# A change to a kernel

A Trainium2 kernel in raw Bass. Each change is traced through the code before it is run; then its result is given, and at the end why.

## The inputs

From the reference program:

~~~python
kernel_name = 'mk_macaron_d1_jaxref_r8_1c05da'
_drawn_inputs = setup_inputs
def setup_inputs(seed: int=0):
    np.random.seed(seed)
    _w = jnp.asarray
    def _L0_attn_setup():
        import jax, jax.numpy as jnp
        import numpy as np
        LR = 0.001
        def _mlp(params, h):
            W1, b1, W2, b2 = params
            return jax.nn.silu(h @ W1 + b1) @ W2 + b2
        key = jax.random.key(seed)
        ks = jax.random.split(key, 6)
        B, S, D = (8, 256, 128)
        sc = 1.0 / np.sqrt(D)
        x = jax.random.normal(ks[0], (B, S, D), dtype=jnp.float32)
        W_Q = jax.random.normal(ks[1], (D, D), dtype=jnp.float32) * sc
        W_KV = jax.random.normal(ks[2], (D, 2 * D), dtype=jnp.float32) * sc
        W1 = jax.random.normal(ks[3], (D, D), dtype=jnp.float32) * sc
        b1 = jnp.zeros((D,), dtype=jnp.float32)
        W2 = jax.random.normal(ks[4], (D, D), dtype=jnp.float32) * sc
        b2 = jnp.zeros((D,), dtype=jnp.float32)
        return {'x': x, 'W_Q': W_Q, 'W_KV': W_KV, 'W1': W1, 'b1': b1, 'W2': W2, 'b2': b2}
    _L0_attn_in = _L0_attn_setup()
    def _L0_ffn_setup():
        import jax, jax.numpy as jnp
        import numpy as np
        TOP_K = 2
        def _mlp(x, w_fc, w_proj):
            return jnp.square(jax.nn.relu(x @ w_fc.T)) @ w_proj.T
        key = jax.random.key(seed)
        ks = jax.random.split(key, 6)
        B, S, D, E = (4, 256, 128, 8)
        d_ff = 4 * D
        x = jax.random.normal(ks[0], (B, S, D), dtype=jnp.float32)
        router_w = jax.random.normal(ks[1], (E, D), dtype=jnp.float32) * 0.02
        w_fc = jax.random.normal(ks[2], (E, d_ff, D), dtype=jnp.float32) * 0.02
        w_proj = jax.random.normal(ks[3], (E, D, d_ff), dtype=jnp.float32) * 0.02
        shared_fc = jax.random.normal(ks[4], (d_ff, D), dtype=jnp.float32) * 0.02
        shared_proj = jax.random.normal(ks[5], (D, d_ff), dtype=jnp.float32) * 0.02
        return {'x': x, 'router_w': router_w, 'w_fc': w_fc, 'w_proj': w_proj, 'shared_fc': shared_fc, 'shared_proj': shared_proj}
    _L0_ffn_in = _L0_ffn_setup()
    _d = {'L0_attn_x': _L0_attn_in['x'], 'L0_attn_W_Q': _L0_attn_in['W_Q'], 'L0_attn_W_KV': _L0_attn_in['W_KV'], 'L0_attn_W1': _L0_attn_in['W1'], 'L0_attn_b1': _L0_attn_in['b1'], 'L0_attn_W2': _L0_attn_in['W2'], 'L0_attn_b2': _L0_attn_in['b2'], 'L0_ffn_router_w': _L0_ffn_in['router_w'], 'L0_ffn_w_fc': _L0_ffn_in['w_fc'], 'L0_ffn_w_proj': _L0_ffn_in['w_proj'], 'L0_ffn_shared_fc': _L0_ffn_in['shared_fc'], 'L0_ffn_shared_proj': _L0_ffn_in['shared_proj']}
    _x0 = _d['L0_attn_x']
    _d['L0_attn_x'] = jax.random.normal(jax.random.fold_in(jax.random.key(seed), 1), (2, 1024, 128), dtype=_x0.dtype)
    del _x0
    return _d
def setup_inputs(seed=0):
    import zlib
    import numpy as np
    out = dict(_drawn_inputs(seed))
    spreads = {'L0_attn_b1': (0.0, 0.1), 'L0_attn_b2': (0.0, 0.1)}
    factors = {'L0_attn_W_KV': 4.576,
     'L0_ffn_router_w': 3.979,
     'L0_ffn_w_fc': 3.785,
     'L0_ffn_w_proj': 3.454}
    for name, (base, spread) in spreads.items():
        noise = np.random.default_rng([zlib.crc32(name.encode()), seed]).standard_normal(out[name].shape)
        drawn = base * np.exp(spread * noise) if base else spread * noise
        out[name] = jnp.asarray(drawn.astype(out[name].dtype))
    for name, factor in factors.items():
        out[name] = (out[name] * factor).astype(out[name].dtype)
    return out
~~~

## The kernel

This version passes the check below. Parts that the changes do not touch are left out, as marked.

~~~python
from contextlib import ExitStack
import concourse.bass as bass
from concourse import mybir
ALU = mybir.AluOpType
ACT = mybir.ActivationFunctionType
AX = mybir.AxisListType
F32 = mybir.dt.float32
F32R = mybir.dt.float32r
I32 = mybir.dt.int32
U32 = mybir.dt.uint32
P = 128
B = 2
S = 1024
T = B * S
STEPS = P // B
NBLK = T // P
GRP = 4
NG = NBLK // GRP
COLS = GRP * P
E = 8
TOPK = 2
FJ = 4
NHID = (E + 1) * FJ
BUFS = 3
PAIR = 2
NPAIR = NBLK // PAIR
PCOLS = PAIR * P
PBUFS = 6
PBANKS = 2
PLAG = 5
ITERS = 7
COARSE = 3
PASSES = PAIR * ITERS
FIRST = 3
FILL = 5 * (PASSES - 4)
TOL = 3e-5
LR = 1e-3
GRAD = LR * 2.0 / (B * P)
EPS = 1e-5
def mk_macaron(nc, x, wq, wkv, w1, b1, w2, w2t, b2, router, experts, out):
    with ExitStack() as ctx:
        def sb(name, shape, dt=F32):
            return ctx.enter_context(nc.sbuf_tensor(name, shape, dt))
        def psum(name):
            return ctx.enter_context(nc.psum_tensor(name, [P, 512], F32))
        def sem(name):
            return ctx.enter_context(nc.semaphore(name))
        bank = [psum(f"bank{i}") for i in range(8)]
# ... lines 49 to 62 left out
        ident = sb("ident", [P, P])
# ... lines 64 to 98 left out
        kk = stage[:, 3 * T:4 * T].rearrange("p (b d) -> p b d", d=P)
# ... lines 100 to 103 left out
        a_t = sb("a_t", [P, P])
        a_rows = sb("a_rows", [P, P])
        aa = sb("aa", [P, P])
        e_t = sb("e_t", [P, P])
        a_r, a_rows_r, aa_r, e_r, ee_r = (sb(n, [P, P], F32R) for n in ("a_r", "a_rows_r", "aa_r", "e_r", "ee_r"))
        w1_r, w2_r, w2t_r, k_r, kk_r = (sb(n, [P, P], F32R) for n in ("w1_r", "w2_r", "w2t_r", "k_r", "kk_r"))
        ed_rows_r = sb("ed_rows_r", [P, 2, 2, P], F32R)
        ed_rows = sb("ed_rows", [P, 3, 2, P])
        th = sb("th", [P, P])
        slope_rows = sb("slope_rows", [P, P])
        b1_half = sb("b1_half", [P, 1])
        ee = sb("ee", [P, P])
        slope_u = sb("slope_u", [P, P])
        slope = sb("slope", [P, P])
# ... lines 118 to 172 left out
        kk_done = sem("kk_done")
        krows_copied = sem("krows_copied")
        kcol_done = sem("kcol_done")
        kcopy_done = sem("kcopy_done")
        vcol_done = sem("vcol_done")
        kT_done = sem("kT_done")
        know_done = sem("know_done")
        round_act = sem("round_act")
        round_dve = sem("round_dve")
        vnow_done = sem("vnow_done")
        h_done = sem("h_done")
        a_done = sem("a_done")
        y_done = sem("y_done")
        aT_done = sem("aT_done")
        arows_done = sem("arows_done")
        aa_mm_done = sem("aa_mm_done")
        aa_done = sem("aa_done")
        e_done = sem("e_done")
        ee_mm_done = sem("ee_mm_done")
        ee_done = sem("ee_done")
        th_done = sem("th_done")
        slope_step = sem("slope_step")
        slopeT_done = sem("slopeT_done")
        sloperows_done = sem("sloperows_done")
        eT_done = sem("eT_done")
        erows_done = sem("erows_done")
        half_done = sem("half_done")
        slope_done = sem("slope_done")
        da_done = sem("da_done")
        d_done = sem("d_done")
        upd_done = sem("upd_done")
        params_done = sem("params_done")
        gap_done = sem("gap_done")
        gap_step = sem("gap_step")
        s_step = sem("s_step")
        s_eT = sem("s_eT")
# ... lines 209 to 232 left out
        def dve_link(dve, ins, at):
            at[0] += 1
            ins.then_inc(dve_step, 1)
            dve.wait_ge(dve_step, at[0])
        def silu_rest(dst, pre, bias, gate):
            return nc.vector.scalar_tensor_tensor(dst, pre, bias, gate, ALU.add, ALU.mult)
        def col(block):
            return bass.ds(block * P, P)
        def rsqrt(dve, at, n):
            X, Y, Z = rs_x[:, 0:n], rs_y[:, 0:n], rs_t[:, 0:n]
            dve_link(dve, nc.vector.tensor_scalar(Z.bitcast(I32), X.bitcast(I32), 1, None, ALU.logical_shift_right), at)
            dve_link(dve, nc.vector.tensor_scalar(Y.bitcast(I32), Z.bitcast(I32), -1.0, float(0x5F3759DF),
                                                  ALU.mult, ALU.add), at)
            for _ in range(3):
                dve_link(dve, nc.vector.tensor_tensor(Z, X, Y, ALU.mult), at)
                dve_link(dve, nc.vector.scalar_tensor_tensor(Z, Z, -0.5, Y, ALU.mult, ALU.mult), at)
                dve_link(dve, nc.vector.scalar_tensor_tensor(Y, Z, 1.5, Y, ALU.add, ALU.mult), at)
        def norm_stats(dve, at, g):
            for b in range(g * GRP, (g + 1) * GRP):
                last = nc.vector.bn_stats(stats[:, b, :], res[:, b, :])
            at[0] += 1
            last.then_inc(dve_step, 1)
            return at[0]
        def norm_moments(dve, at, g, stats_there):
            dve.wait_ge(dve_step, stats_there)
            for b in range(g * GRP, (g + 1) * GRP):
                last = nc.vector.bn_aggr(mv[:, b, :], stats[:, b, :])
            at[0] += 1
            last.then_inc(dve_step, 1)
        def normalise(dve, at):
            dve.wait_ge(dve_step, at[0])
            dve_link(dve, nc.vector.tensor_scalar(rs_x[:, 0:NBLK], mv[:, :, 1], EPS, None, ALU.add), at)
            rsqrt(dve, at, NBLK)
            for b in range(NBLK):
                nc.vector.tensor_scalar(ln[:, b, :], res[:, b, :], mv[:, b, 0:1], rs_y[:, b:b + 1],
                                        ALU.subtract, ALU.mult).then_inc(ln_done, 1)
        def route(dve, at, f):
            n3 = [P, NBLK, E]
# ... lines 271 to 274 left out
            nc.vector.tensor_tensor(logits[:], logits[:], stat1[:].unsqueeze(2).to_broadcast(n3),
                                    ALU.subtract).then_inc(shifted_done, 1)
            dve.wait_ge(exp_done, f + 1)
            dve_link(dve, nc.vector.tensor_reduce(stat1[:], probs[:], AX.X, ALU.add), at)
# ... lines 279 to 304 left out
        def add_out_rows(dve, u, g):
            dve.wait_ge(out_rows_done, u + 2)
            r = res[:].rearrange("p b d -> p (b d)")[:, bass.ds(g * COLS, COLS)]
            return nc.vector.tensor_tensor(r, r, bank[5][:], ALU.add).then_inc(res_done, 1)
        def split_matmul(out_ap, w_h, w_l, x_h, x_l, start, stop):
            nc.tensor.matmul(out_ap, w_h, x_h, start=start, stop=False)
            nc.tensor.matmul(out_ap, w_h, x_l, start=False, stop=False)
            return nc.tensor.matmul(out_ap, w_l, x_h, start=False, stop=stop)
        def weight_parts(m, which):
            k, j = divmod(m, FJ)
            return (w[:, k, which, j * P:(j + 1) * P] for w in (w_hi, w_lo))
        def load_params(eng, done):
            for dst, src in ((w1_sb, w1), (w2_sb, w2), (w2t_sb, w2t), (b1_sb, b1.rearrange("(p a) -> p a", a=1)),
                             (b2_sb, b2.rearrange("(p a) -> p a", a=1))):
                eng.dma_start(dst[:], src).then_inc(done, 16)
# ... lines 320 to 335 left out
        def ffn_groups(eng, group):
            group(0, True, False)
            with eng.Fori(1, NG - 1) as g:
                group(g, False, False)
            group(NG - 1, False, True)
        def xs_buf(k):
            return {E: 2, E + 1: 0}.get(k, k % 2)
        def pe_ffn_group(pe, g, first, last):
            n0 = g * NHID
            def scaled_transposes(k):
                pe.wait_ge(xs_done, g * (E + 1) + (k + 1))
                for b in range(GRP):
                    last_one = nc.tensor.transpose(bank[4][:, b * P:(b + 1) * P], xs[:, k % 2 if k <= E else 0, b, :],
                                                   ident[:])
                last_one.then_inc(xsT_done, 1)
            def project(m):
                if m == 0:
                    pe.wait_ge(outT_copied, g + (NG + 1))
                pe.wait_ge(hi_done, n0 + (m + 1))
                pe.wait_ge(lo_odd_done if m % 2 else lo_even_done, g * (NHID // 2) + (m // 2 + 1))
                split_matmul(bank[3][:], *weight_parts(m % NHID, 1), hid_hi[:, m % BUFS, :], hid_lo[:, m % BUFS, :],
                             m == 0, m % NHID == NHID - 1).then_inc(out_mm_done, 1)
# ... lines 358 to 376 left out
        def pe_out_rows(pe, u, cols=out_t[:]):
            pe.wait_ge(outT_copied, u + 2)
            pe.wait_ge(res_done, u + 1)
            for b in range(GRP):
                last = nc.tensor.transpose(bank[5][:, b * P:(b + 1) * P], cols[:, b * P:(b + 1) * P], ident[:])
            last.then_inc(out_rows_done, 1)
        def act_ffn(act, f):
            def split_weights(experts):
                for k in experts:
                    act.wait_ge(w_in[k], 16)
                    nc.scalar.copy(w_hi[:, k].rearrange("p a n -> p (a n)"),
                                   stage[:, k * W:(k + 1) * W]).then_inc(w_hi_done, 1)
            if f == 0:
                split_weights(range(5))
            for g in range(NG):
                n = f * NG + g
                act.wait_ge(lnT_done, n + 1)
                nc.scalar.copy(ln_t[:, g * COLS:(g + 1) * COLS], bank[g % 2][:]).then_inc(lnT_copied, 1)
            if f == 0:
                split_weights(range(5, E + 1))
# ... lines 397 to 401 left out
        def act_ffn_group(act, g, first, last):
            n0 = g * NHID
            def transposed(k):
                act.wait_ge(xsT_done, g * (E + 1) + (k + 1 + 2))
                nc.scalar.copy(xs_hi[:, xs_buf(k), :], bank[4][:]).then_inc(xsT_hi, 1)
            def squared(m):
                act.wait_ge(relu_done, n0 + (m + 1 + BUFS))
                act.wait_ge(out_mm_done, n0 + (m + 1))
                nc.scalar.activation(hid_hi[:, m % BUFS, :], relu[:, m % BUFS, :], ACT.Square).then_inc(hi_done, 1)
            def output(g):
                act.wait_ge(out_mm_done, g * NHID + (NHID + BUFS))
                act.wait_ge(out_rows_done, g + (NG + 1))
                nc.scalar.mul(out_t[:], bank[3][:], 0.5).then_inc(outT_copied, 1)
# ... lines 415 to 432 left out
        def fill(s):
            order = []
            for m in range(NHID + PLAG):
                order += [("hid", m)] * (m < NHID) + [("out", m - PLAG)]
            s, slots = s - FIRST, FILL - FIRST
            mine = order[len(order) * s // slots:len(order) * (s + 1) // slots] if 0 <= s < slots else []
            return [(kind, m) for kind, m in mine if m >= 0]
        def hidden_of(slots):
            return [m for s in slots for kind, m in fill(s) if kind == "hid"]
        def pe_fill(pe, n, slots, first=False):
            def scaled_transposes(k):
                pe.wait_ge(p_xs_done, n * (E + 1) + (k + 1))
                for b in range(PAIR):
                    last = nc.tensor.transpose(bank[7][:, b * P:(b + 1) * P], xs[:, k % 2, b, :], ident[:])
                last.then_inc(p_xsT_done, 1)
# ... lines 448 to 474 left out
            def transposed(k):
                act.wait_ge(p_xsT_done, n * (E + 1) + (k + 1 + 2))
                nc.scalar.copy(xs_hi[:, k % 2, 0:PCOLS], bank[7][:, 0:PCOLS]).then_inc(p_xsT_hi, 1)
            def squared(m):
                act.wait_ge(p_relu_done, n * NHID + (m + 1 + PBANKS))
                act.wait_ge(p_out_mm_done, n * NHID + (m + 1))
                nc.scalar.activation(hi_p[:, m % PBUFS, :], relu_p[:, m % PBUFS, :],
                                     ACT.Square).then_inc(p_hi_done, 1)
# ... lines 483 to 497 left out
            def rest_of_transposed(k):
                dve.wait_ge(p_xsT_hi, n * (E + 1) + (k + 1))
                nc.vector.tensor_tensor(xs_lo[:, k % 2, 0:PCOLS], bank[7][:, 0:PCOLS],
                                        xs_hi[:, k % 2, 0:PCOLS].bitcast(F32), ALU.subtract).then_inc(p_xsT_lo, 1)
# ... lines 502 to 511 left out
        def pool_pair(pool, n):
            def scale(k):
                pool.wait_ge(p_xsT_done, n * (E + 1) + (k + 1 + (k == 0)))
                nc.gpsimd.tensor_tensor(xs[:, k % 2, 0:PAIR], ln[:, bass.ds(n * PAIR, PAIR), :],
                                        root[:, bass.ds(n * PAIR, PAIR), k:k + 1].to_broadcast([P, PAIR, P]),
                                        ALU.mult).then_inc(p_xs_done, 1)
            for k in range(3):
                scale(k)
            for m in range(NHID):
# ... lines 521 to 528 left out
                nc.gpsimd.tensor_tensor(lo_p[:, m % PBUFS, :], sq_p[:, m % PBUFS, :],
                                        hi_p[:, m % PBUFS, :].bitcast(F32), ALU.subtract).then_inc(p_lo_done, 1)
        def act_next(act, n, part):
            cols = bass.ds(n * PCOLS, PCOLS)
            if part == "out":
                act.wait_ge(p_out_mm_done, n * NHID + (NHID + PBUFS))
                nc.scalar.mul(out_t[:, 0:PCOLS], bank[6][:, 0:PCOLS], 0.5).then_inc(p_outT_copied, 1)
            elif part == "ln":
                act.wait_ge(ln1T_done, n + 1)
                nc.scalar.copy(ln_t[:, cols], bank[7][:, 0:PCOLS]).then_inc(ln1T_copied, 1)
            elif part == "k":
                act.wait_ge(kv_mm_done, 2 * n + 1)
                nc.scalar.copy(k_new[:], bank[4][:, 0:PCOLS]).then_inc(kcol_done, 1)
            elif part == "k_rows":
                nc.scalar.copy(k_rows[:, bass.ds(n * PAIR, PAIR), :].rearrange("p b d -> p (b d)"),
                               bank[6][:, 0:PCOLS]).then_inc(krows_copied, 1)
        def pe_next(pe, n, part):
# ... lines 546 to 555 left out
            elif part in ("k", "v"):
                pe.wait_ge(ln1T_copied, n + 1)
                which = "kv".index(part)
                nc.tensor.matmul(bank[4 + which][:, 0:PCOLS], wkv_sb[:, which * P:(which + 1) * P],
                                 ln_t[:, bass.ds(n * PCOLS, PCOLS)], start=True, stop=True).then_inc(kv_mm_done, 1)
            elif part == "kk":
                pe.wait_ge(p_outT_copied, n + 2)
                pe.wait_ge(kcol_done, n + 1)
                for b in range(PAIR):
                    last = nc.tensor.transpose(bank[6][:, b * P:(b + 1) * P], k_new[:, b * P:(b + 1) * P], ident[:])
                last.then_inc(kT_done, 1)
                for b in range(PAIR):
                    last = nc.tensor.matmul(bank[4][:, b * P:(b + 1) * P], k_new[:, b * P:(b + 1) * P],
                                            k_new[:, b * P:(b + 1) * P], start=True, stop=True)
                last.then_inc(kk_mm_done, 1)
        NORM_STEPS = 15
        PARAMS_AHEAD = 4
        def dve_next(dve, n, part):
            X, Y, Z = rs_x[:, 0:PAIR], rs_y[:, 0:PAIR], rs_t[:, 0:PAIR]
            at = {"res": 0, "stats": 1, "aggr": 2, "seed": 3, "newton0": 6, "newton1": 9, "newton2": 12}
            def link(ins):
                step[0] += 1
                ins.then_inc(p_norm_step, 1)
                dve.wait_ge(p_norm_step, n * NORM_STEPS + step[0])
            step = [at.get(part, 0)]
            if part == "res":
                dve.wait_ge(p_out_rows_done, n + 1)
                rows = res[:].rearrange("p b d -> p (b d)")[:, bass.ds(n * PCOLS, PCOLS)]
                link(nc.vector.tensor_tensor(rows, rows, bank[7][:, 0:PCOLS], ALU.add))
            elif part == "stats":
                for b in range(PAIR):
                    last = nc.vector.bn_stats(stats[:, b, :], res[:, bass.ds(n * PAIR + b, 1), :]
                                              .rearrange("p a d -> p (a d)"))
                link(last)
            elif part == "aggr":
                for b in range(PAIR):
                    last = nc.vector.bn_aggr(mv[:, b, :], stats[:, b, :])
                link(last)
            elif part == "seed":
                link(nc.vector.tensor_scalar(X, mv[:, 0:PAIR, 1], EPS, None, ALU.add))
                link(nc.vector.tensor_scalar(Z.bitcast(I32), X.bitcast(I32), 1, None, ALU.logical_shift_right))
                link(nc.vector.tensor_scalar(Y.bitcast(I32), Z.bitcast(I32), -1.0, float(0x5F3759DF),
                                             ALU.mult, ALU.add))
            elif part.startswith("newton"):
                link(nc.vector.tensor_tensor(Z, X, Y, ALU.mult))
                link(nc.vector.scalar_tensor_tensor(Z, Z, -0.5, Y, ALU.mult, ALU.mult))
                link(nc.vector.scalar_tensor_tensor(Y, Z, 1.5, Y, ALU.add, ALU.mult))
            elif part == "ln":
                for b in range(PAIR):
                    last = nc.vector.tensor_scalar(ln1[:, b, :], res[:, bass.ds(n * PAIR + b, 1), :]
                                                   .rearrange("p a d -> p (a d)"), mv[:, b, 0:1], rs_y[:, b:b + 1],
                                                   ALU.subtract, ALU.mult)
                last.then_inc(ln1_done, 1)
            elif part == "v":
                dve.wait_ge(kv_mm_done, 2 * n + 2)
                nc.vector.tensor_copy(v_t[:, bass.ds(n * PCOLS, PCOLS)], bank[5][:, 0:PCOLS]).then_inc(vcol_done, 1)
            elif part == "k":
                dve.wait_ge(kcol_done, n + 1)
                nc.vector.tensor_copy(k_t[:, bass.ds(n * PCOLS, PCOLS)], k_new[:]).then_inc(kcopy_done, 1)
            elif part == "kk":
                dve.wait_ge(kk_mm_done, n + 1)
                nc.vector.scalar_tensor_tensor(
                    kk[:, bass.ds(n * PAIR, PAIR), :], bank[4][:, 0:PCOLS].rearrange("p (b d) -> p b d", d=P), 1.0,
                    nmask[:].rearrange("p b t -> p (b t)").unsqueeze(1).to_broadcast([P, PAIR, P]),
                    ALU.add, ALU.mult).then_inc(kk_done, 1)
        QY_BANK = (4, 6, 7, 0)
        def coarse(i):
            return 1 <= i <= COARSE
        def kind(full, rounded, i):
            return rounded if coarse(i) else full
        def buf(i):
            return 2 if i == ITERS - 1 else i % 2
        def mm(out_bank, lhs_t, rhs, start=True, stop=True):
            return nc.tensor.matmul(out_bank[:, 0:P], lhs_t, rhs, start=start, stop=stop)
        mask = nmask[:].rearrange("p b t -> p (b t)")
        W = 2 * FJ * P
# ... lines 632 to 654 left out
        def _(pool):
# ... lines 656 to 677 left out
            for k in range(E + 1):
                pool.wait_ge(w_hi_done, k + 1)
                nc.gpsimd.tensor_tensor(w_lo[:, k].rearrange("p a n -> p (a n)"), stage[:, k * W:(k + 1) * W],
                                        w_hi[:, k].rearrange("p a n -> p (a n)").bitcast(F32),
                                        ALU.subtract).then_inc(w_lo_done, 1)
            pool.wait_ge(root_done, 1)
            with pool.Fori(0, NPAIR) as n:
                pool_pair(pool, n)
            pool.wait_ge(root_done, 2)
            def ffn_group(g, first, last):
                def scale(k, g):
                    pool.wait_ge(xsT_done, g * (E + 1) + (k + 1 + (k == 0)))
                    nc.gpsimd.tensor_tensor(xs[:, k % 2], ln[:, bass.ds(g * GRP, GRP), :],
                                            root[:, bass.ds(g * GRP, GRP), k:k + 1].to_broadcast([P, GRP, P]),
                                            ALU.mult).then_inc(xs_done, 1)
# ... lines 693 to 695 left out
                for m in range(1, NHID, 2):
# ... lines 697 to 699 left out
                    nc.gpsimd.tensor_tensor(hid_lo[:, m % BUFS, :], sq[:, m % BUFS, :],
                                            hid_hi[:, m % BUFS, :].bitcast(F32),
                                            ALU.subtract).then_inc(lo_odd_done, 1)
                    k, j = divmod(m + 9, FJ)
                    if j == 0 and k <= E:
# ... lines 705 to 709 left out
        def _(act):
# ... lines 711 to 716 left out
            def scan_pair(b, n):
                def side(t, point):
                    if n is None:
                        u = t - 2
                        if point == "e" and u in range(T // PCOLS):
                            act.wait_ge(q_done, u + 1)
                            nc.scalar.copy(ln_t[:, u * PCOLS:(u + 1) * PCOLS],
                                           bank[4 + u % 2][:, 0:PCOLS]).then_inc(q_copied, 1)
                        return
                    act_fill(act, n, {"a": (), "rows": (5 * t - 1, 5 * t), "slope": (5 * t + 1,),
                                      "e": (5 * t + 2, 5 * t + 3)}[point])
                    for part in {(PASSES - 4, "a"): ("out",), (PASSES - 1, "a"): ("ln",),
                                 (PASSES - 1, "slope"): ("k",)}.get((t, point), ()):
                        act_next(act, n, part)
                for q in range(PAIR):
                    c = b * PAIR + q
                    for i in range(ITERS):
                        n1 = c * ITERS + (i + 1)
                        t = q * ITERS + i
                        act.wait_ge(h_done, n1)
                        nc.scalar.activation(kind(a_t, a_r, i)[:], bank[0][:, 0:P], ACT.Silu, bias=b1_sb[:]).then_inc(a_done, 1)
                        if i == 0:
                            act.wait_ge(half_done, c + 1)
                        nc.scalar.activation(th[:], bank[0][:, 0:P], ACT.Tanh, bias=b1_half[:],
                                             scale=0.5).then_inc(th_done, 1)
                        side(t, "a")
                        act.wait_ge(aT_done, n1)
                        nc.scalar.copy(kind(a_rows, a_rows_r, i)[:], bank[3][:, 0:P]).then_inc(arows_done, 1)
                        side(t, "rows")
                        if t == 0:
                            act.wait_ge(kT_done, b + 1)
                        act.wait_ge(slopeT_done, n1)
                        nc.scalar.copy(slope_rows[:], bank[3][:, P:2 * P]).then_inc(sloperows_done, 1)
                        if t == 0:
                            act_next(act, b, "k_rows")
                        side(t, "slope")
                        if i == 0:
                            act.wait_ge(krows_copied, b + 2)
                            act.wait_ge(upd_done, 5 * c + 1)
                        act.wait_ge(eT_done, n1)
                        if i in (1, ITERS - 1):
                            act.wait_ge(gap_step, 2 * c + 1 + (i > 1))
                        nc.scalar.copy(kind(ed_rows, ed_rows_r, i + 1)[:, buf(i), 0, :], bank[3][:, 2 * P:3 * P]).then_inc(erows_done, 1)
                        if i == 0:
                            nc.scalar.copy(krow_now[:], k_rows[:, bass.ds(c, 1), :].rearrange("p a d -> p (a d)"))\
                              .then_inc(know_done, 1)
                            nc.scalar.copy(w1_r[:], w1_sb[:]).then_inc(round_act, 1)
                            nc.scalar.copy(k_r[:], k_t[:, col(c)]).then_inc(round_act, 1)
                        side(t, "e")
            act_fill(act, 0, range(FILL))
# ... lines 767 to 776 left out
            with act.If(ok == 0):
                act.wait_ge(params_in, 16 * 12)
                with act.Fori(0, NBLK) as c:
# ... lines 780 to 782 left out
                    with act.Fori(0, STEPS) as t:
                        n1 = c * STEPS + t + 1
                        act.wait_ge(s_h, n1)
                        nc.scalar.activation(sg[:], bank[0][:, 0:P], ACT.Sigmoid, bias=b1_sb[:]).then_inc(s_sg, 1)
                        act.wait_ge(s_aT, n1)
                        nc.scalar.copy(a_rows[:], bank[5][:, 0:P]).then_inc(s_arows, 1)
                        act.wait_ge(s_slopeT, n1)
                        nc.scalar.copy(slope_rows[:], bank[7][:, 0:P]).then_inc(s_sloperows, 1)
                act.wait_ge(s_params, 5 * S + 1)
            for g in range(NG):
# ... lines 793 to 802 left out
        def _(dve):
# ... lines 804 to 809 left out
            def update(params, signal):
                for w, sums, count in params:
                    dve.wait_ge(upd_done if signal is params_done else s_upd, count)
                    nc.vector.tensor_tensor(w, w, sums, ALU.subtract).then_inc(signal, 1)
            def half_bias(c):
                dve.wait_ge(params_done, 5 * c + 1)
                nc.vector.tensor_scalar(b1_half[:], b1_sb[:], 0.5, None, ALU.mult).then_inc(half_done, 1)
            def targets(c):
                dve.wait_ge(params_done, 5 * c + 3)
                nc.vector.tensor_scalar(v_now[:], v_t[:, col(c)], b2_sb[:], GRAD, ALU.subtract,
                                        ALU.mult).then_inc(vnow_done, 1)
            def compare(u, parts):
                new, old = ed_rows[:, buf(ITERS - 1)], ed_rows[:, buf(ITERS - 2)]
                for part in parts:
                    if part == 0:
                        nc.vector.tensor_tensor(gap[:], new, old, ALU.subtract).then_inc(gap_step, 1)
                    elif part < 5:
                        k = part - 1
                        x = (new[:, 0], new[:, 1], gap[:, 0, :], gap[:, 1, :])[k]
                        dve.wait_ge(gap_step, 2 * u + 1)
                        ins = nc.vector.tensor_tensor_reduce(gap_sq[:, k, :], x, x, 1.0, 0.0, ALU.mult, ALU.add,
                                                             norms_now[:, k:k + 1])
                        if part == 4:
                            ins.then_inc(gap_step, 1)
                    elif part == 5:
                        dve.wait_ge(gap_step, 2 * u + 2)
                        nc.vector.tensor_tensor(norms[:], norms[:], norms_now[:], ALU.add).then_inc(gap_done, 1)
            def scan_pair(b, n):
                def side(t, point):
                    if n is None:
                        return
                    dve_fill(dve, n, {"start": (5 * t - 2,), "y": (), "d": (5 * t - 1, 5 * t),
                                      "ee": (5 * t + 1, 5 * t + 2)}[point])
                    for part in {(PASSES - 4, "ee"): ("res",), (PASSES - 3, "start"): ("stats",),
                                 (PASSES - 3, "d"): ("aggr",), (PASSES - 3, "ee"): ("seed", "newton0"),
                                 (PASSES - 2, "d"): ("newton1",),
                                 (PASSES - 2, "ee"): ("newton2", "ln"),
                                 (PASSES - 1, "ee"): ("v", "k")}.get((t, point), ()):
                        dve_next(dve, n, part)
                for q in range(PAIR):
                    c = b * PAIR + q
                    for i in range(ITERS):
                        n1 = c * ITERS + (i + 1)
                        t = q * ITERS + i
                        side(t, "start")
                        dve.wait_ge(a_done, n1)
                        dve.wait_ge(th_done, n1)
                        a_now = kind(a_t, a_r, i)[:].bitcast(F32)
                        nc.vector.scalar_tensor_tensor(slope_u[:], a_now, 1.0, th[:], ALU.subtract,
                                                       ALU.mult).then_inc(slope_step, 1)
                        dve.wait_ge(slope_step, n1)
                        nc.vector.scalar_tensor_tensor(slope[:], slope_u[:], 1.0, a_now, ALU.subtract,
                                                       ALU.subtract).then_inc(slope_done, 1)
                        side(t, "y")
                        if i == 0:
                            dve.wait_ge(vnow_done, c + 1)
                        dve.wait_ge(y_done, n1)
                        nc.vector.scalar_tensor_tensor(kind(e_t, e_r, i)[:], bank[1][:, 0:P], GRAD, v_now[:], ALU.mult,
                                                       ALU.subtract).then_inc(e_done, 1)
                        if i < ITERS - 1:
                            dve.wait_ge(aa_mm_done, c * (ITERS - 1) + (i + 1))
                            nc.vector.scalar_tensor_tensor(kind(aa, aa_r, i + 1)[:], bank[0][:, 0:P], 1.0, mask, ALU.add,
                                                           ALU.mult).then_inc(aa_done, 1)
                        if t == 0:
                            dve_next(dve, b, "kk")
                        side(t, "d")
                        dve.wait_ge(da_done, n1)
                        dve.wait_ge(sloperows_done, n1)
                        if i in (1, ITERS - 1):
                            dve.wait_ge(gap_step, 2 * c + 1 + (i > 1))
                        nc.vector.scalar_tensor_tensor(kind(ed_rows, ed_rows_r, i + 1)[:, buf(i), 1, :], bank[2][:, 0:P], -0.5, slope_rows[:],
                                                       ALU.mult, ALU.mult).then_inc(d_done, 1)
                        if i < ITERS - 1:
                            dve.wait_ge(ee_mm_done, c * (ITERS - 1) + (i + 1))
                            nc.vector.tensor_tensor(kind(ee, ee_r, i + 1)[:], bank[1][:, 0:P], mask, ALU.mult).then_inc(ee_done, 1)
                        if i == 0:
                            dve.wait_ge(params_done, 5 * c + 4)
                            if q == 0:
                                dve.wait_ge(kk_done, b + 1)
                            nc.vector.tensor_copy(w2_r[:], w2_sb[:]).then_inc(round_dve, 1)
                            nc.vector.tensor_copy(w2t_r[:], w2t_sb[:]).then_inc(round_dve, 1)
                            nc.vector.tensor_copy(kk_r[:], kk[:, bass.ds(c, 1), :].rearrange("p a d -> p (a d)"))\
                              .then_inc(round_dve, 1)
                        if i < 6:
                            compare(c, (i,))
                        side(t, "ee")
                    more = n is not None or q < PAIR - 1
                    update(((w1_sb[:], bank[0][:, 0:P], 5 * c + 3), (b1_sb[:], bank[0][:, P:P + 1], 5 * c + 3),
                            (w2_sb[:], bank[3][:, 0:P], 5 * c + 5), (b2_sb[:], bank[3][:, P:P + 1], 5 * c + 5)),
                           params_done)
                    if more:
                        half_bias(c + 1)
                    update(((w2t_sb[:], bank[1][:, 0:P], 5 * c + 6),), params_done)
                    if more:
                        if q == PAIR - 1:
# ... lines 905 to 934 left out
            with dve.If(ok == 0):
                dve.wait_ge(params_in, 16 * 12)
                with dve.Fori(0, NBLK) as c:
                    with dve.Fori(0, STEPS) as t:
# ... lines 939 to 944 left out
                        dve.wait_ge(s_sg, n + 1)
                        silu_rest(a_t[:], bank[0][:, 0:P], b1_sb[:], sg[:]).then_inc(s_a, 1)
                        dve.wait_ge(s_y, n + 1)
                        nc.vector.scalar_tensor_tensor(e_t[:], bank[1][:, 0:P], GRAD, v_now[:], ALU.mult,
                                                       ALU.subtract).then_inc(s_e, 1)
                        dve.wait_ge(s_a, n + 1)
                        nc.vector.scalar_tensor_tensor(slope_u[:], sg[:], 1.0, a_t[:], ALU.subtract,
                                                       ALU.mult).then_inc(s_step, 1)
                        dve.wait_ge(s_step, 3 * n + 2)
                        nc.vector.tensor_tensor(slope[:], sg[:], slope_u[:], ALU.subtract).then_inc(s_slope, 1)
                        dve.wait_ge(s_eT, n + 1)
                        nc.vector.tensor_scalar(ed_rows[:, 0, 0, :], bank[6][:, 0:P], own, None,
# ... lines 957 to 977 left out
            def ffn_group(g, first, last):
                def rest_of_transposed(k):
                    dve.wait_ge(xsT_hi, g * (E + 1) + (k + 1))
                    nc.vector.tensor_tensor(xs_lo[:, xs_buf(k), :], bank[4][:], xs_hi[:, xs_buf(k), :].bitcast(F32),
                                            ALU.subtract).then_inc(xsT_lo, 1)
                def low(m):
                    dve.wait_ge(sq_done, g * NHID + (m + 1 + BUFS))
                    dve.wait_ge(hi_done, g * NHID + (m + 1))
                    dve.wait_ge(out_mm_done, g * NHID + (m + 1))
                    nc.vector.tensor_tensor(hid_lo[:, m % BUFS, :], sq[:, m % BUFS, :],
                                            hid_hi[:, m % BUFS, :].bitcast(F32),
                                            ALU.subtract).then_inc(lo_even_done, 1)
                if first:
                    rest_of_transposed(0)
# ... lines 992 to 1008 left out
        def _(pe):
# ... lines 1010 to 1017 left out
            def queries(u):
                if u >= 2:
                    pe.wait_ge(q_copied, u - 1)
                nc.tensor.matmul(bank[4 + u % 2][:, 0:PCOLS], wq_sb[:], ln_t[:, u * PCOLS:(u + 1) * PCOLS],
                                 start=True, stop=True).then_inc(q_done, 1)
            def scan_pair(b, n):
                def side(t, *slots):
                    if n is None:
                        if slots[0] == 3 and t - 2 in range(T // PCOLS):
                            queries(t - 2)
                        return
                    pe_fill(pe, n, [5 * t + s for s in slots])
                    for part in {(PASSES - 4, 2): ("out",), (PASSES - 1, 0): ("ln",),
                                 (PASSES - 1, 1): ("k",)}.get((t, slots[0]), ()):
                        pe_next(pe, n, part)
                for q in range(PAIR):
                    c = b * PAIR + q
                    for i in range(ITERS):
                        n1 = c * ITERS + (i + 1)
                        t = q * ITERS + i
                        old = buf(i - 1)
                        if i == 0:
                            pe.wait_ge(params_done, 5 * c + 1)
                            mm(bank[0], w1_sb[:], k_t[:, col(c)]).then_inc(h_done, 1)
                            if q == 0:
                                pe_next(pe, b, "kk")
                        else:
                            pe.wait_ge(aa_done, c * (ITERS - 1) + i)
                            if i == 1:
                                pe.wait_ge(round_act, 2 * c + 2)
                                pe.wait_ge(round_dve, 3 * c + 3)
                            if coarse(i):
                                mm(bank[0], w1_r[:], k_r[:], stop=False)
                            else:
                                mm(bank[0], w1_sb[:], k_t[:, col(c)], stop=False)
                            pe.wait_ge(d_done, c * ITERS + i)
                            if t == 1:
                                pe.wait_ge(kk_done, b + 1)
                            kk_now = kk_r[:] if coarse(i) else kk[:, bass.ds(c, 1), :].rearrange("p a d -> p (a d)")
                            mm(bank[0], kind(ed_rows, ed_rows_r, i)[:, old, 1, :], kk_now,
                               start=False).then_inc(h_done, 1)
                            pe.wait_ge(ee_done, c * (ITERS - 1) + i)
                            pe.wait_ge(erows_done, c * ITERS + i)
                            mm(bank[1], kind(ed_rows, ed_rows_r, i)[:, old, 0, :], kind(aa, aa_r, i)[:], stop=False)
                        side(t, 0)
                        pe.wait_ge(a_done, n1)
                        if i == 0:
                            pe.wait_ge(params_done, 5 * c + 4)
                        a_now, e_now = kind(a_t, a_r, i)[:], kind(e_t, e_r, i)[:]
                        mm(bank[1], kind(w2_sb, w2_r, i)[:], a_now, start=(i == 0)).then_inc(y_done, 1)
                        nc.tensor.transpose(bank[3][:, 0:P], a_now.bitcast(F32), ident[:]).then_inc(aT_done, 1)
                        if i < ITERS - 1:
                            pe.wait_ge(th_done, n1)
                            mm(bank[0], a_now, a_now).then_inc(aa_mm_done, 1)
                        side(t, 1)
                        pe.wait_ge(arows_done, n1)
                        pe.wait_ge(slope_done, n1)
                        nc.tensor.transpose(bank[3][:, P:2 * P], slope[:], ident[:]).then_inc(slopeT_done, 1)
                        if i:
                            mm(bank[2], kind(ee, ee_r, i)[:], kind(a_rows, a_rows_r, i)[:], stop=False)
                        side(t, 2)
                        pe.wait_ge(e_done, n1)
                        mm(bank[2], e_now, kind(w2t_sb, w2t_r, i)[:], start=(i == 0)).then_inc(da_done, 1)
                        if i < ITERS - 1:
                            mm(bank[1], e_now, e_now).then_inc(ee_mm_done, 1)
                        pe.wait_ge(sloperows_done, n1)
                        nc.tensor.transpose(bank[3][:, 2 * P:3 * P], e_now.bitcast(F32), ident[:]).then_inc(eT_done, 1)
                        if i < ITERS - 1:
                            side(t, 3, 4)
                    if n is not None and q == PAIR - 1:
                        pe_next(pe, n, "v")
                    side(q * ITERS + ITERS - 1, 3)
                    e_last, d_last = (ed_rows[:, buf(ITERS - 1), k, :] for k in range(2))
                    pe.wait_ge(know_done, c + 1)
                    pe.wait_ge(d_done, (c + 1) * ITERS)
                    mm(bank[0], krow_now[:], d_last).then_inc(upd_done, 1)
                    nc.tensor.matmul(bank[0][:, P:P + 1], d_last, ones[:, 0:1], start=True, stop=True)\
                      .then_inc(upd_done, 1)
                    pe.wait_ge(erows_done, (c + 1) * ITERS)
                    mm(bank[3], a_rows[:], e_last).then_inc(upd_done, 1)
                    nc.tensor.matmul(bank[3][:, P:P + 1], e_last, ones[:, 0:1], start=True, stop=True)\
                      .then_inc(upd_done, 1)
                    mm(bank[1], e_last, a_rows[:]).then_inc(upd_done, 1)
                    side(q * ITERS + ITERS - 1, 4)
            pe_route(pe, 0)
# ... lines 1103 to 1112 left out
            pe.wait_ge(gap_done, NBLK + 1)
            nc.tensor.matmul(bank[7][0:1, 0:4], ones[:, 0:1], norms[:], start=True, stop=True).then_inc(total_done, 1)
            pe.wait_ge(flag_done, 1)
            ok = pe.value_load(flag[0:1, 0:1], min_val=0, max_val=1)
            with pe.If(ok == 0):
                pe.wait_ge(params_in, 16 * 12)
                with pe.Fori(0, NBLK) as c:
                    with pe.Fori(0, STEPS) as t:
# ... lines 1121 to 1124 left out
                        pe.wait_ge(s_a, n + 1)
                        mm(bank[1], w2_sb[:], a_t[:]).then_inc(s_y, 1)
                        nc.tensor.transpose(bank[5][:, 0:P], a_t[:], ident[:]).then_inc(s_aT, 1)
                        pe.wait_ge(s_e, n + 1)
                        mm(bank[2], e_t[:], w2t_sb[:]).then_inc(s_da, 1)
                        nc.tensor.transpose(bank[6][:, 0:P], e_t[:], ident[:]).then_inc(s_eT, 1)
                        pe.wait_ge(s_slope, n + 1)
                        nc.tensor.transpose(bank[7][:, 0:P], slope[:], ident[:]).then_inc(s_slopeT, 1)
                        pe.wait_ge(s_arows, n + 1)
                        pe.wait_ge(s_ed, 2 * n + 2)
# ... lines 1135 to 1145 left out
            for g in range(NG):
                pe.wait_ge(qa_done, g + 1)
                nc.tensor.matmul(bank[QY_BANK[g]][:], w2_sb[:], q_hid[g], start=True, stop=True).then_inc(qy_done, 1)
                if g:
                    pe_out_rows(pe, g - 1, q_out[:, (g - 1) % 2, :])
# ... lines 1151 to 1153 left out
def kernel(**inputs):
# ... lines 1155 to 1175 left out
    args = {n: nc.dram_tensor(n, v.shape, mybir.dt.from_np(v.dtype), kind="ExternalInput").ap()
            for n, v in arrays.items()}
    out = nc.dram_tensor("out", (B, S, P), F32, kind="ExternalOutput").ap()
# ... lines 1179 to 1182 left out
~~~

## The check

Each version is built for the chip and then run in the instruction-level simulator with its race detector on. The run must end, and the outputs must be finite and agree with the reference within bounds. A version can fail by a data race, a semaphore race, a deadlock, NaN or inf, wrong values, a read of memory that it has not written, or a refusal by the build. The simulator fills memory that was never written with NaN and refuses most reads of bytes that still belong to an earlier tile.

## Change 1, to the kernel above

~~~diff
--- before.py
+++ after.py
@@ -32,7 +32,7 @@
 COARSE = 3
 PASSES = PAIR * ITERS
 FIRST = 3
-FILL = 5 * (PASSES - 4)
+FILL = 5 * (PASSES - 4) + 3
 TOL = 3e-5
 LR = 1e-3
 GRAD = LR * 2.0 / (B * P)
~~~

### Trace

1. The diff has one hunk: `FILL = 5 * (PASSES - 4)` becomes `FILL = 5 * (PASSES - 4) + 3`. PASSES = PAIR * ITERS = 14, so FILL goes from 50 to 53. It touches `fill(s)`, every `range(FILL)` prologue, and through them the p_* semaphores, bank 6, bank 7 and the six-deep `hi_p`, `lo_p`, `relu_p` rings. No shape or buffer changes.

2. The order list in `fill`: NHID = 9 * 4 = 36 and PLAG = 5, so m runs over 41 values, giving 36 "hid" entries and 41 "out" entries, 77 in all. Hid 35 is at index 70, out 30 at 71, and out 31 to 35 at 72 to 76.

3. Old distribution: slots = 47. Relative slot 43 covers 3311//47 = 70 to 3388//47 = 72, so hid 35 is in slot 46. The last relative slot, 46, covers 75 to 77, so out 34 and 35 are in slot 49.

4. New distribution: slots = 50. First trip, s = 3: indices 0 to 0 (77//50 = 1), hid 0. Middle trip, relative 25: 1925//50 = 38 to 2002//50 = 40, hid 19 and out 14. Relative 46: 70 to 72, so hid 35 is in slot 49. Relative 47, 48 and 49 cover 72 to 73, 73 to 75 and 75 to 77. Out 31 is in slot 50, outs 32 and 33 in slot 51, outs 34 and 35 in slot 52. No entry is lost or repeated.

5. Is each slot still visited? PE calls `side(t, 0)`, `side(t, 1)`, `side(t, 2)` and `side(t, 3, 4)` with `5 * t + s`. Slot 52 is t = 10, s = 2, so it is visited. ACT visits 49 and 50 at (10, "rows"), 51 at "slope", 52 and 53 at "e". DVE visits 49 and 50 at (10, "d"), 51 and 52 at (10, "ee"). Coverage closes.

6. Does the prologue follow? `act_fill(act, 0, range(FILL))` grows with FILL, so ACT's slots 50 to 52 are included for pair 0. The PE and DVE prologue calls are in left-out lines. Nothing interleaves with the scan in ACT's printed prologue call.

7. Next the part tied to a fixed place. On ACT, `(PASSES - 4, "a"): ("out",)` fires at t = 10, point "a". It runs `act.wait_ge(p_out_mm_done, n * NHID + (NHID + PBUFS))`, that is 36n + 42. `squared(m)` waits for 36n + m + 1 to reuse a ring of six, which is out m - 6 finished, so the semaphore stands six ahead. The value 36n + 42 therefore means all 36 outs of pair n, out 35 included.

8. Where does PE issue out 35 in the scan? Slot 52 belongs to `side(t, 2)` at t = 10 (q = 1, i = 3). `pe_fill` is partly left out, but it receives exactly slot 52 there, and `fill(52)` holds outs 34 and 35. On PE's stream, before that call, stand `pe.wait_ge(arows_done, n1)` and `pe.wait_ge(slope_done, n1)`. For c = 1, i = 3, n1 = 1 * 7 + 4 = 11.

9. Who raises `arows_done` to 11? ACT's `nc.scalar.copy(kind(a_rows, a_rows_r, i)[:], bank[3][:, 0:P]).then_inc(arows_done, 1)` of the same pass. In ACT's code it stands after `side(t, "a")`, which holds the wait of step 7. With one increment per pass, arows_done is 10 when ACT arrives there.

10. Could another engine break this? Every `arows_done` increment printed comes from that ACT copy. The out matmuls are TensorE work, and PE takes its waits in stream order, so it cannot pass `arows_done >= 11` to reach slot 52. ACT is likewise an in-order stream. The cycle is ACT waiting for 36n + 42, PE waiting for arows_done 11, and the copy waiting behind ACT's own wait. In the old code out 35 was in slot 49, PE's (9, 4), ahead of all of pass 10, so the cycle did not exist.

11. A second cycle appears likely: hid 35 is now in slot 49, which ACT receives at (10, "rows"), after its "out" part. Its square is needed for out 35. The caller lines of `squared` in act_fill are left out, so this adds support only; step 9 does not depend on it.

12. Data hazards: PE's "out" part at (10, 2) comes after slot 52 in the same call, and DVE's "res" at (10, "ee") comes after its last fill slots. Neither is reached before the stop. No value can go wrong earlier from the redistribution, since the ring waits go by m and not by slot.

13. Weighing: the cycle of steps 7 to 10 closes on every schedule the first time a scan pair carries a following pair (n not None). No race or wrong value ranks ahead of it. The forecast is that the run stops in a deadlock at pass 10 of that pair.

Verdict before the run: it deadlocks (chance of passing: 2 in 100).

### Result

The version deadlocked.

~~~text
DeadlockException: Deadlock detected!
simulate(): machine quiescent with 7 timeline(s) still parked — deadlock:
  Core 0: ACT waits for PE, PE waits for ACT.
  The program has branches, so an instruction said to be still to come may never run.
  Core 0: ACT is stuck at I-1722 (Activation, kernel.py:535): p_out_mm_done (Sem146) is 76 and must be >= 78. PE I-5940 (Matmult, kernel.py:312) adds 1 on each pass of its loop, and PE is stuck in that loop at I-6569; 35 more instructions would add to it.
  Core 0: PE is stuck at I-6569 (EventSemaphore, just before kernel.py:1075): arows_done (Sem169) is 10 and must be >= 11. ACT I-1225 (TensorCopy, kernel.py:744) adds 1 on each pass of its loop, and ACT is stuck in that loop at I-1722; 27 more instructions would add to it.
  Core 0: DVE is stuck at I-3840 (EventSemaphore, just before kernel.py:508): p_relu_done (Sem142) is 73 and must be >= 74. ACT I-1269 (Activation, kernel.py:489) adds 1 on each pass of its loop, and ACT is stuck in that loop at I-1722; 35 more instructions would add to it.
  Core 0: PL is stuck at I-473 (EventSemaphore, just before kernel.py:529): p_hi_done (Sem144) is 70 and must be >= 71. ACT I-1290 (Activation, kernel.py:481) adds 1 on each pass of its loop, and ACT is stuck in that loop at I-1722; 35 more instructions would add to it.
  Core 0: SP is stuck at I-73 (TensorLoad, kernel.py:645): flag_done (Sem193) is 0 and must be >= 1. DVE I-4314 (TensorCopy, kernel.py:932) would add 1, but comes 259 instructions after I-3840, where DVE is stuck.
~~~

## Trying a fix

Steps 7 to 10 found it. `p_out_mm_done` stands at 76, below 78, since outs 34 and 35 sit in slot 52, behind PE's `arows_done` wait (10, below 11). ACT's "out" must follow slot 51, yet precede its `eT_done` wait: point "slope".

~~~diff
--- before.py
+++ after.py
@@ -726,5 +726,5 @@
                     act_fill(act, n, {"a": (), "rows": (5 * t - 1, 5 * t), "slope": (5 * t + 1,),
                                       "e": (5 * t + 2, 5 * t + 3)}[point])
-                    for part in {(PASSES - 4, "a"): ("out",), (PASSES - 1, "a"): ("ln",),
+                    for part in {(PASSES - 4, "slope"): ("out",), (PASSES - 1, "a"): ("ln",),
                                  (PASSES - 1, "slope"): ("k",)}.get((t, point), ()):
                         act_next(act, n, part)
~~~

At "slope" ACT has already copied `a_rows` and `slope_rows`, so PE can reach slot 52, then its own "out" part. The DVE stop at `p_relu_done` 74 suggests hidden 35's square product precedes `da_done`. The main risk is the left-out `act_fill`: its last `squared` must come by slot 51. The old order needed it by slot 48, three slots earlier, so that is likely. Chance of passing: 88 in 100.

The patched version passed the check.

The run confirms the order at "slope"; the patched version was not run on a chip. The patch is a cure: `FILL` stays 53, and ACT's "out" scaling only comes later, behind its `slopeT_done` wait. The try's "must follow slot 51" is a guess at the left-out lines of `act_fill`: the part must follow the square of hidden 35. That it must precede the `eT_done` wait rests on left-out lines too: PE's own "out" part, whose lines are not printed, stands before the transpose that raises `eT_done`. Point "rows" also follows the `a_rows` copy, but was not tried.

## Why change 1 failed

The deciding rule comes from the code: each engine's stream meets its waits in order, and here each awaited increment stands behind the other engine's wait. The Trainium skill's page on debugging hangs lists an unsatisfiable set of semaphore waits as a cause of hangs, so a chip would hang too (not run). In the passing kernel outs 34 and 35 stood in slot 49, in PE's t = 9.

The trace in hindsight. Steps 7 to 10 decided it and hold, with step 4 supplying the slot. The six-ahead start of `p_out_mm_done` was inferred from `squared`; the reported 76 agrees with it, as 36 + 6 + 34. Step 11 rested on the left-out lines of `act_fill`. The message supports it: `p_relu_done` at 73 of 74 fits relu 35 not yet done by ACT, and `p_hi_done` at 70 of 71 fits square 34 not done, so ACT was itself behind on inputs of outs 34 and 35. The patched version covers this too, since ACT's "out" part now comes after its slots 49 to 51, and the run passed.

To carry over. When a constant that spreads background work over the slots of a pipelined loop changes, recompute the slot of the last entry on each engine. Compare it with the fixed point where another engine waits for all of that work, including the waits that stand before the slot.
